# A change to a kernel

A Trainium2 kernel in raw Bass. Each change is traced through the code before it is run; then its result is given, and at the end why.

## The kernel

This version passes the check below. Parts that the changes do not touch are left out, as marked.

~~~python
import numpy as np
import concourse.bass as bass
from concourse import mybir
from contextlib import ExitStack
F32, F32R, BF16 = mybir.dt.float32, mybir.dt.float32r, mybir.dt.bfloat16
I32, U16 = mybir.dt.int32, mybir.dt.uint16
ACT = mybir.ActivationFunctionType
ALU = mybir.AluOpType
AX = mybir.AxisListType
B, S, C = 16, 128, 256
P = 128
CB = C // P
TOK = B * S
# ... lines 14 to 17 left out
CH, CD = 16, 8
NE0, NS0 = 8, 8
SEL, UPD = NE0 * NS0, NE0 * NS0
FW = SEL + UPD + NE0
HQ, HKV, HD = 16, 4, 16
G, D = 8, 128
UW = 4 * D
# ... lines 25 to 29 left out
E, I = 8, 512
# ... lines 31 to 46 left out
        self.eng, self.sem, self.base, self.n, self.i, self.per = eng, sem, 0, 0, None, 0
# ... lines 48 to 85 left out
def build(nc, io, stop=99):
    ctx = ExitStack()
    with ctx:
        held = []
        def sem(name):
            held.append(nc.alloc_semaphore(name=name))
            return held[-1]
# ... lines 93 to 97 left out
        def sbuf(c, name, shape, dt):
            return c.enter_context(nc.sbuf_tensor(name, shape, dt))
        X = sbuf(ctx, "X", [P, B, C], F32)
        XT = sbuf(ctx, "XT", [P, CB, TOK], F32)
        small = sbuf(ctx, "small", [P, NSMALL], F32)
        ident = sbuf(ctx, "ident", [P, P], F32)
# ... lines 104 to 145 left out
def norm_layer(tag, nc, io, sem, sbuf, X, XT, small, ident, ps, col, cols, from_channels=False,
# ... lines 147 to 149 left out
    ctx = ExitStack()
    HB = B // 2
    with ctx:
        st = stats if stats is not None else sbuf(ctx, tag + "_st", [P, B, 6], F32)
        total, diff, var, rstd, shift, power = (sbuf(ctx, f"{tag}_m{k}", [P, B], F32) for k in range(6))
        s_tok = sem(tag + "_tok")
        s_var = sem(tag + "_var")
        s_rstd = sem(tag + "_rstd")
# ... lines 158 to 162 left out
        s_cst = sem(tag + "_cst")
# ... lines 164 to 172 left out
        with nc.Block() as block:
# ... lines 174 to 191 left out
            def _(pe):
# ... lines 193 to 211 left out
                if back:
                    for tg in range(NTG):
                        half, odd = tg // 2, tg % 2
# ... lines 215 to 229 left out
            def _(act):
                def evacuate(tg):
                    for k in range(CB):
                        act.wait_ge(s_back, tg * 2 + k + 1)
                        out, bank = XT[:, k, tg * W512:(tg + 1) * W512], ps[tg * 2 + k][:, :]
                        if affine:
                            ins = act.activation(out, bank, ACT.Identity, bias=col(affine[1], k), scale=col(affine[0], k))
                        else:
                            ins = act.activation(out, bank, ACT.Copy)
# ... lines 239 to 259 left out
            def _(dve):
                link = Links(dve, s_link)
                def statistics(half):
                    if through:
                        dve.wait_ge(d_in[half], 16)
                    if stats is None:
                        for b in range(half * HB, half * HB + HB):
                            if from_channels and b % 2 == 0:
                                dve.wait_ge(s_tok, b // 2 + 1)
                            ins = dve.bn_stats(st[:, b, :], tile(b))
# ... lines 270 to 293 left out
    ctx = ExitStack()
# ... lines 295 to 360 left out
def conv_layer(ct, d_c, nc, io, sem, sbuf, X, XT, small, ident, ps, col, cols):
    ctx = ExitStack()
    with ctx:
# ... lines 364 to 366 left out
        kv = sbuf(ctx, "kv", [P, 2, CB, W512], F32)
        prod = sbuf(ctx, "prod", [P, CB, W512], F32)
        d_t = [sem(f"b_dt{k}") for k in range(4)]
        s_rev, s_tz, s_kv, s_mm, s_prod, s_red, s_add = (sem("b_" + n) for n in
                                                        ("rev", "tz", "kv", "mm", "prod", "red", "add"))
        HB = B // 2
# ... lines 373 to 377 left out
        with nc.Block() as block:
# ... lines 379 to 388 left out
            def _(pool):
# ... lines 390 to 394 left out
                def products(u):
                    if u.before(2):
                        pool.wait_ge(s_mm, u.n - 1)
                    half = (u.g % 2) * HB
                    for k in range(CB):
                        c = ct_v[:, k, half:half + HB, bass.ds(head(u) * CD, CD)]
                        ins = pool.tensor_tensor(kv[:, u.g % 2, k, :].rearrange("p (b j i) -> p b j i", j=CD, i=CD),
# ... lines 402 to 419 left out
            def _(dve):
# ... lines 421 to 427 left out
                def queries(u):
                    dve.wait_ge(s_mm, u.n + 1)
                    half = (u.g % 2) * HB
# ... lines 431 to 446 left out
def routed_layer(nc, io, sem, sbuf, X, XT, small, ident, ps, col, cols):
    ctx = ExitStack()
    with ctx:
# ... lines 450 to 453 left out
        cst = sbuf(ctx, "cst", [P, FW], F32)
        ones = sbuf(ctx, "c_ones", [P, P], F32)
        prio = sbuf(ctx, "prio", [P, NE0], F32)
        u_ = sbuf(ctx, "u_", [P, B, SEL + UPD], F32)
# ... lines 458 to 460 left out
        sc = sbuf(ctx, "sc", [P, B, NE0], F32)
# ... lines 462 to 471 left out
        s_one, s_pr, s_cm, s_cst, s_mm, s_u, s_z, s_ex, s_mk, s_t, s_te, s_o, s_x, s_link = (
# ... lines 473 to 475 left out
        with nc.Block() as block:
# ... lines 477 to 488 left out
            def _(pool):
                pool.memset(ones[:, :], 1.0)
                for n in range(NE0):
                    ins = pool.memset(prio[:, n:n + 1], float(NE0 - n))
# ... lines 493 to 526 left out
            def _(act):
                for b in range(B):
                    ins = act.activation(sq[:, b, :], X[:, b, :], ACT.Square, accum_out=xx[:, b:b + 1])
# ... lines 530 to 537 left out
            def _(dve):
# ... lines 539 to 552 left out
                for q in range(B // 2):
# ... lines 554 to 557 left out
                    ins = dve.tensor_copy(xm[:, 2 * q:2 * q + 2, :], bank[:, :, SEL + UPD:FW])
# ... lines 559 to 584 left out
                for h in range(2):
                    bs = slice(h * 8, h * 8 + 8)
                    ins = dve.tensor_tensor(mk[:, bs, 0:UPD].rearrange("p b (n s) -> p b n s", s=NS0),
# ... lines 588 to 596 left out
def causal_layer(row_stats, quant, nc, io, sem, sbuf, X, XT, small, ident, ps, col, cols):
    ctx = ExitStack()
    with ctx:
        QB = HQ // HKV
# ... lines 601 to 608 left out
        qt = sbuf(ctx, "qt_", [P, 2, QB * P], F32)
        kd = sbuf(ctx, "kd", [P, 2, HKV, P], F32)
        v = sbuf(ctx, "d_v", [P, 2, HKV, HD + 1], F32)
        neg = sbuf(ctx, "neg", [P, 2, HKV], F32)
        sb_ = sbuf(ctx, "sb_", [P, 2, HKV, P], F32)
        pt = sbuf(ctx, "pt_", [P, 2, HKV, P], F32)
        rec = sbuf(ctx, "rec", [P, QB, HKV], F32)
# ... lines 616 to 620 left out
        (s_cst, s_xs, s_mm, s_q, s_k, s_s, s_mx, s_sub, s_ex, s_tp, s_cp, s_c, s_rc, s_cn, s_ct, s_cc, s_o, s_x) = (
            sem("d_" + n) for n in ("cst", "xs", "mm", "q", "k", "s", "mx", "sub", "ex", "tp", "cp", "c", "rc", "cn",
                                    "ct", "cc", "o", "x"))
        bQ, bK, bS, bT, bC, bF = ps[0], ps[1], ps[2:4], ps[4:6], ps[6], ps[7]
        PEEL = 2
        PER = 2 * QB
        def batch(u):
            return u.b * 2 + u.g // QB
        with nc.Block() as block:
# ... lines 630 to 653 left out
            def _(pe):
# ... lines 655 to 676 left out
                def scores(u):
# ... lines 678 to 722 left out
            def _(act):
# ... lines 724 to 730 left out
                def queries(u):
# ... lines 732 to 738 left out
                def exps(u):
# ... lines 740 to 748 left out
                def context(u):
# ... lines 750 to 752 left out
                    act.wait_ge(s_o, batch(u) + 1)
                    act.activation(cxt[:, :, :], bF[:, 0:C].rearrange("p (k s) -> p k s", k=CB),
                                   ACT.Copy).then_inc(s_cc, 1)
# ... lines 756 to 766 left out
            def _(dve):
                dve.sem_inc(s_x, 1)
                quant.constants(dve, col, cols).then_inc(s_const, 1)
                dve.wait_ge(s_const, 1)
                dve.wait_ge(s_cst, 4)
# ... lines 772 to 783 left out
                def maxima(u):
                    dve.wait_ge(s_s, u.n + 1)
                    bank = bS[u.g % 2][:, :].rearrange("p (h k) -> p h k", h=HKV)
                    dve.tensor_reduce(neg[:, u.g % 2, :], bank, AX.X, ALU.max).then_inc(s_mx, 1)
                    dve.wait_ge(s_mx, u.n + 1)
                    if u.before(2):
                        dve.wait_ge(s_tp, u.n - 1)
                    dve.tensor_tensor(sb_[:, u.g % 2, :, :], bank,
                                      neg[:, u.g % 2, :].unsqueeze(2).to_broadcast([P, HKV, P]),
                                      ALU.subtract).then_inc(s_sub, 1)
                def normal(u):
# ... lines 795 to 799 left out
                    dve.reciprocal(rec[:, :, :], c[:, :, :, HD]).then_inc(s_rc, 1)
# ... lines 801 to 806 left out
                def residual(u):
# ... lines 808 to 810 left out
                    dve.wait_ge(s_o, b + 2)
                    x = X[:, bass.ds(b, 1), :].rearrange("p a c -> p (a c)")
                    dve.tensor_tensor(x, x, bF[:, C:2 * C], ALU.add).then_inc(s_x, 1)
                def statistics(u):
                    if u.g % QB == QB - 1:
                        b = batch(u)
                        dve.wait_ge(s_x, b + 2)
# ... lines 818 to 825 left out
                dve.wait_ge(s_x, B + 1)
class Weights:
# ... lines 828 to 855 left out
    def scale(self, act, w, i):
# ... lines 857 to 862 left out
        for a, z, j in parts:
            ins = act.activation(raw[:, a:z], raw[:, a:z], ACT.Copy, scale=self.quant.fold[:, j, k:k + 1])
        if parts:
            ins.then_inc(self.s_scl, 1)
        else:
            act.sem_inc(self.s_scl, 1)
    def sums(self, dve, w, i):
# ... lines 870 to 874 left out
        dve.tensor_reduce(mean, self.raw(w, i)[:, 0:heads * D].rearrange("p (h d) -> p h d", d=D), AX.X, ALU.add
                          ).then_inc(self.s_sum, 1)
        dve.wait_ge(self.s_sum, self.count(w, i))
        dve.tensor_scalar(mean, mean, -1.0 / D, None, ALU.mult).then_inc(self.s_avg, 1)
    def centre(self, dve, w, i):
        heads = self.heads(w, i)
        dve.wait_ge(self.s_avg, self.count(w, i))
        hd = self.raw(w, i)[:, 0:heads * D].rearrange("p (h d) -> p h d", d=D)
        dve.tensor_tensor(hd, hd, self.mean[:, 0:heads].unsqueeze(2).to_broadcast([P, heads, D]), ALU.add
                          ).then_inc(self.s_ctr, 1)
    def high(self, act, w, i):
        act.wait_ge(self.s_ctr, self.count(w, i))
        act.activation(self.quant.whi[:, w % 2, i // CB, i % CB, :], self.raw(w, i), ACT.Copy).then_inc(self.s_hi, 1)
    def low(self, pool, w, i):
        pool.wait_ge(self.s_hi, self.count(w, i))
        pool.tensor_tensor(self.quant.wlo[:, w % 2, i // CB, i % CB, :], self.raw(w, i),
                           self.quant.whi[:, w % 2, i // CB, i % CB, :].bitcast(F32), ALU.subtract).then_inc(self.s_lo, 1)
    def rows_high(self, act, w, i):
        act.wait_ge(self.d_p, 16 * (w - self.first) + 16)
        act.activation(self.quant.phi[:, w % 2, i, :, :], self.raw_rows(w, i), ACT.Copy).then_inc(self.s_phi, 1)
    def rows_low(self, pool, w, i):
        pool.wait_ge(self.s_phi, self.count(w, i, 2))
        pool.tensor_tensor(self.quant.plo[:, w % 2, i, :, :], self.raw_rows(w, i),
                           self.quant.phi[:, w % 2, i, :, :].bitcast(F32), ALU.subtract).then_inc(self.s_plo, 1)
class Quant:
    def __init__(self, ctx, sbuf):
        self.whi = sbuf(ctx, "whi", [P, 2, 2, CB, UW], F32R)
        self.wlo = sbuf(ctx, "wlo", [P, 2, 2, CB, UW], F32R)
# ... lines 903 to 909 left out
    def constants(self, dve, col, cols):
# ... lines 911 to 915 left out
        for h, names in enumerate((("qw", "qb", "kw", "kb"), ("qxw", "qxb", "kxw", "kxb"))):
            for j, name in enumerate(names):
                k = (float(D) ** -0.5 if j < 2 else 1.0) * (1.0 if j % 2 else float(D) ** 0.5)
                ins = dve.tensor_scalar(self.aff[:, h, j:j + 1], col(name), k, None, ALU.mult)
        return ins
# ... lines 921 to 923 left out
    ctx = ExitStack()
# ... lines 925 to 932 left out
def round_codes(ctx, xq, quant, nc, io, sem, sbuf, X, XT, small, ident, ps, col, cols):
# ... lines 934 to 938 left out
    p2 = sbuf(ctx, "p20", [P, 2, TOK], BF16)
# ... lines 940 to 942 left out
    s_y, s_clamp, s_power, s_magic, s_signs, s_z, s_acted, s_copied = (
        sem("e_" + n) for n in ("y", "clamp", "power", "magic", "signs", "z", "acted", "copied"))
# ... lines 945 to 948 left out
    with nc.Block() as block:
# ... lines 950 to 958 left out
        def _(pe):
            pe.wait_ge(s_signs, 4)
            for n in range(N):
                for q in range(TILES):
# ... lines 963 to 970 left out
                    pe.matmul(bank(n, q), minus[:, :], m[:, n % 2, at], start=False, stop=True).then_inc(s_z, 1)
        @block.scalar
        def _(act):
            def scaled(n):
                if n >= 3:
                    act.wait_ge(s_z, (n - 2) * TILES)
                act.activation(y[:, n % 3, :], XT[:, n % CB, :], ACT.Copy,
                               scale=quant.inv[:, n // CB, n % CB:n % CB + 1]).then_inc(s_y, 1)
            scaled(0)
            scaled(1)
            for n in range(N):
                if n + 2 < N:
                    scaled(n + 2)
                for q in range(BY_ACT):
                    act.wait_ge(s_z, n * TILES + q + 1)
                    act.activation(code(n, q), bank(n, q), ACT.Copy).then_inc(s_acted, 1)
            act.wait_ge(s_acted, N * BY_ACT)
        @block.vector
        def _(dve):
            halves = [slice(h * HALF, (h + 1) * HALF) for h in range(2)]
            def round_up(n):
                dve.wait_ge(s_y, n + 1)
                for h in halves:
                    dve.tensor_scalar(y[:, n % 3, h], y[:, n % 3, h], FP8_MAX, -FP8_MAX, ALU.min, ALU.max).then_inc(s_clamp, 1)
                for i, h in enumerate(halves):
                    dve.wait_ge(s_clamp, 2 * n + i + 1)
                    dve.tensor_scalar(p2[:, n % 2, h].bitcast(U16), y[:, n % 3, h].bitcast(U16), 0x7F80, None,
                                      ALU.bitwise_and).then_inc(s_power, 1)
                if n >= 2:
                    dve.wait_ge(s_z, (n - 1) * TILES)
                for i, h in enumerate(halves):
                    dve.wait_ge(s_power, 2 * n + i + 1)
                    dve.tensor_scalar(m[:, n % 2, h], p2[:, n % 2, h], FP8_MIN_NORMAL, ROUND, ALU.max, ALU.mult
                                      ).then_inc(s_magic, 1)
            def copied(n):
                for q in range(BY_ACT, TILES):
                    dve.wait_ge(s_z, n * TILES + q + 1)
# ... lines 1008 to 1014 left out
class Pair:
    def __init__(self, n):
        self.n, self.w, self.b = n, n // B, n % B
        self.cross, self.p = divmod(self.w, PAIRS)
        self.slot, self.par, self.place = self.w % 2, n % 2, n % 4
def in_steps(stages):
    units = 2 * PAIRS * B
    for step in range(units + max(lag for _, lag in stages)):
        for stage, lag in stages:
            if 0 <= step - lag < units:
                stage(Pair(step - lag))
def attention(xq, row_stats, quant, nc, io, sem, sbuf, X, XT, small, ident, ps, col, cols):
    ctx = ExitStack()
    QW = 2 * D
    HEADS = 4
    UNITS = 2 * PAIRS * B
    SELF = PAIRS * B
    KEYS, VALUES, CROSS = 1, 2, 3
    CHI, CLO = 0, 1
    invsm, aff, pscale = quant.invsm, quant.aff, quant.pscale
    whi, wlo, phi, plo = quant.whi, quant.wlo, quant.phi, quant.plo
    with ctx:
        weights = Weights("aw_", quant, 1, io, sem, sbuf, ctx)
        raw = sbuf(ctx, "raw_context", [P, 2, CB, S], F32)
        stat = sbuf(ctx, "stat", [P, 2, 18], F32)
# ... lines 1040 to 1050 stand in the diff
        tot = sbuf(ctx, "tot", [P, 2, HEADS], F32)
        rec = sbuf(ctx, "rec_", [P, 2, HEADS], F32)
        y = sbuf(ctx, "y", [P, 2, HEADS * S], BF16)
        m = sbuf(ctx, "m", [P, 2, HEADS * S], BF16)
# ... lines 1055 to 1064 stand in the diff
        def context(u, after):
            b = u.n - (SELF - B) - after
            return b if 0 <= b < B else None
        def piece(u, first, every, count):
            i, off = divmod(u.b - first, every)
            return i if u.w + 1 < 2 * PAIRS and off == 0 and 0 <= i < count else None
        with nc.Block() as block:
            @block.sync
            def _(sp):
                def load_weights(u):
                    if piece(u, 1, 1, 1) is not None:
                        weights.load(sp, u.w + 1)
                        weights.load_rows(sp, u.w + 1)
                def load_context(u):
                    b = context(u, 1)
                    if b is None:
                        return
                    if b >= 2:
                        sp.wait_ge(s_clo, b - 1)
                    sp.dma_start(raw[:, b % 2, :, :], io["ctxT"].rearrange("(k p) n -> p k n", p=P)[
                        :, :, b * S:(b + 1) * S]).then_inc(d_c[b % 2], 16)
# ... lines 1086 to 1092 stand in the diff
                    if u.w and u.b == 0:
                        pe.wait_ge(weights.s_lo, weights.count(u.w, CB - 1))
                    x = columns(CROSS if u.cross else 0, u.b)
                    for k in range(CB):
                        pe.matmul(bQ[:, :], x[:, k, :], whi[:, u.slot, 0, k, :], start=(k == 0), stop=False)
                        mm = pe.matmul(bQ[:, :], x[:, k, :], wlo[:, u.slot, 0, k, :], start=False, stop=(k == CB - 1))
                    mm.then_inc(s_q, 1)
# ... lines 1100 to 1105 stand in the diff
                        if u.p == 0:
                            pe.wait_ge(s_clo, u.b + 1)
                        hi, lo = columns(CHI, u.b), columns(CLO, u.b)
                        for k in range(CB):
                            pe.matmul(bKV[:, :], hi[:, k, :], whi[:, u.slot, 1, k, :], start=(k == 0), stop=False)
                            pe.matmul(bKV[:, :], hi[:, k, :], wlo[:, u.slot, 1, k, :], start=False, stop=False)
                            mm = pe.matmul(bKV[:, :], lo[:, k, :], whi[:, u.slot, 1, k, :], start=False, stop=(k == CB - 1))
                    else:
                        for a, e, j in ((0, QW, KEYS), (QW, UW, VALUES)):
                            x = columns(j, u.b)
                            for k in range(CB):
                                pe.matmul(bKV[:, a:e], x[:, k, :], whi[:, u.slot, 1, k, a:e], start=(k == 0), stop=False)
                                mm = pe.matmul(bKV[:, a:e], x[:, k, :], wlo[:, u.slot, 1, k, a:e], start=False,
                                               stop=(k == CB - 1))
                    mm.then_inc(s_kv, 1)
                def turn_q(u):
                    pe.wait_ge(s_qn, u.n + 1)
                    if u.n >= 1:
                        pe.wait_ge(s_qt, u.n)
                    for h in range(HEADS):
                        mm = pe.transpose(bTQ[:, h * S:(h + 1) * S], qn[:, u.par, h, :], ident[:, :])
                    mm.then_inc(s_tq, 1)
                def turn_k(u):
                    pe.wait_ge(s_kvn, u.n + 1)
# ... lines 1130 to 1136 stand in the diff
                    pe.wait_ge(s_kt, u.n + 1)
                    if u.n >= 1:
                        pe.wait_ge(s_ex, u.n)
                    for h in range(HEADS):
                        mm = pe.matmul(bS[:, h * S:(h + 1) * S], qkt[:, u.par, h, :], qkt[:, u.par, HEADS + h // 2, :],
                                       start=True, stop=True)
                    mm.then_inc(s_sc, 1)
# ... lines 1144 to 1160 stand in the diff
                    if u.n >= 1:
                        pe.wait_ge(s_x, u.n)
                    if u.w and u.b == 0:
                        pe.wait_ge(weights.s_plo, weights.count(u.w, 1, 2))
                    for h in range(HEADS):
                        for part in (phi, plo):
# ... lines 1167 to 1174 stand in the diff
                    b = context(u, 3)
                    if b is None:
                        return
                    act.wait_ge(d_c[b % 2], 16 * (b // 2) + 16)
                    act.wait_ge(s_kv, SELF - B + b + 1)
                    act.activation(columns(CHI, b), raw[:, b % 2, :, :], ACT.Copy).then_inc(s_chi, 1)
                def prepare(u):
                    i = piece(u, 3, 1, PIECES)
                    if i is not None:
                        weights.scale(act, u.w + 1, i)
                    i = piece(u, 7, 2, PIECES)
                    if i is not None:
                        if u.w:
                            act.wait_ge(s_kv, u.w * B)
                        weights.high(act, u.w + 1, i)
                    i = piece(u, 10, 2, 2)
                    if i is not None:
                        if u.w:
                            act.wait_ge(s_w, u.w * B)
                        weights.rows_high(act, u.w + 1, i)
                def turned_q(u):
                    act.wait_ge(s_tq, u.n + 1)
                    if u.n >= 2:
                        act.wait_ge(s_sc, u.n - 1)
                    a = aff[:, u.cross, :]
                    act.activation(qkt[:, u.par, 0:HEADS, :], bTQ[:, :].rearrange("p (h s) -> p h s", h=HEADS),
                                   ACT.Identity, bias=a[:, 1:2], scale=a[:, 0:1]).then_inc(s_qt, 1)
                def turned_k(u):
                    act.wait_ge(s_tk, u.n + 1)
                    if u.n >= 2:
                        act.wait_ge(s_sc, u.n - 1)
# ... lines 1206 to 1211 stand in the diff
                        act.wait_ge(s_tp, u.n - 1)
                    for h in range(HEADS):
                        ins = act.activation(pr[:, u.par, h, :], bS[:, h * S:(h + 1) * S], ACT.Exp,
                                             bias=neg[:, u.par, h:h + 1], accum_out=tot[:, u.par, h:h + 1])
                    ins.then_inc(s_ex, 1)
                def turned_p(u):
# ... lines 1218 to 1224 stand in the diff
                        act.wait_ge(s_t, u.n - 1)
                    for h in range(HEADS):
                        head = HEADS * u.w + h
# ... lines 1228 to 1240 stand in the diff
                        return
                    pool.wait_ge(s_chi, b + 1)
                    pool.tensor_tensor(columns(CLO, b), raw[:, b % 2, :, :], columns(CHI, b).bitcast(F32),
                                       ALU.subtract).then_inc(s_clo, 1)
                def prepare(u):
                    i = piece(u, 7, 2, PIECES)
                    if i is not None:
                        if u.w:
                            pool.wait_ge(s_kv, u.w * B)
                        weights.low(pool, u.w + 1, i)
                    i = piece(u, 10, 2, 2)
                    if i is not None:
                        if u.w:
                            pool.wait_ge(s_w, u.w * B)
# ... lines 1255 to 1267 stand in the diff
                                       rec[:, u.par, :].unsqueeze(2).to_broadcast([P, HEADS, S]), ALU.mult).then_inc(s_pn, 1)
                def rounded(u):
                    pool.wait_ge(s_t, u.n + 1)
# ... lines 1271 to 1303 stand in the diff
                        dve.wait_ge(s_ex, u.n - 1)
                    dve.tensor_reduce(neg[:, u.par, :], bS[:, :].rearrange("p (h s) -> p h s", h=HEADS),
                                      AX.X, ALU.max, negate=True).then_inc(s_neg, 1)
                def reciprocals(u):
                    dve.wait_ge(s_ex, u.n + 1)
                    if u.n >= 2:
                        dve.wait_ge(s_pn, u.n - 1)
                    dve.reciprocal(rec[:, u.par, :], tot[:, u.par, :]).then_inc(s_rec, 1)
                def clamp(u):
                    dve.wait_ge(s_y, u.n + 1)
                    dve.tensor_scalar(y[:, u.par, :], y[:, u.par, :], FP8_MAX, -FP8_MAX, ALU.min, ALU.max).then_inc(s_yc, 1)
                def power(u):
                    dve.wait_ge(s_yc, u.n + 1)
                    if u.n >= 2:
                        dve.wait_ge(s_z, u.n - 1)
                    dve.tensor_scalar(m[:, u.par, :].bitcast(U16), y[:, u.par, :].bitcast(U16), 0x7F80, None,
                                      ALU.bitwise_and).then_inc(s_p2, 1)
                def magic(u):
                    dve.wait_ge(s_p2, u.n + 1)
                    dve.tensor_scalar(m[:, u.par, :], m[:, u.par, :], FP8_MIN_NORMAL, ROUND, ALU.max, ALU.mult).then_inc(s_m, 1)
                def rounding(u):
                    dve.wait_ge(s_m, u.n + 1)
                    dve.tensor_tensor(t[:, u.par, :], y[:, u.par, :], m[:, u.par, :], ALU.add).then_inc(s_t, 1)
                def residual(u):
                    dve.wait_ge(s_w, u.n + 1)
                    dve.scalar_tensor_tensor(X[:, u.b, :], bW[:, 0:C], pscale[:, 0:1], X[:, u.b, :], ALU.mult, ALU.add
                                             ).then_inc(s_x, 1)
                    if u.w == 2 * PAIRS - 1:
                        dve.wait_ge(s_x, u.n + 1)
                        dve.bn_stats(row_stats[:, u.b, :], X[:, u.b, :])
                def prepare(u):
                    i = piece(u, 5, 2, PIECES)
                    if i is not None:
                        weights.sums(dve, u.w + 1, i)
# ... lines 1338 to 1345 stand in the diff
        self.gate = sbuf(ctx, "moe_gate", [P, CB, E], F32)
        self.low = sbuf(ctx, "w_low", [P, 2, E, 2 * I], F32R)
        self.high = sbuf(ctx, "w_high", [P, 2, E, 2 * I], F32R)
        self.w2 = sbuf(ctx, "w2", [P, E, 2 * I], F32)
        self.up_loaded = nc.alloc_semaphore(name="experts_up_loaded")
        self.w2_loaded = nc.alloc_semaphore(name="experts_w2_loaded")
    def load_up(self, sp, io, experts):
        for e in experts:
            for i, name in enumerate(("w1", "w3")):
# ... lines 1355 to 1362 left out
def moe_layer(experts, nc, io, sem, sbuf, X, XT, small, ident, ps, col, cols):
    ctx = ExitStack()
# ... lines 1365 to 1369 left out
    with ctx:
        spare = XT[:, :, :].rearrange("p k n -> p (k n)")
        HB = B // 2
        taken = HB * ROW
        xrow = [spare[:, 0:taken].rearrange("p (b c) -> p b c", b=HB),
                sbuf(ctx, "f_xrow", [P, HB, ROW], F32)[:, :, :]]
        buf = []
        for n, inner in ((B, E),) * 7 + ((E, B), (1, E * B), (1, P), (1, P), (NT + 1, E)):
            buf.append(spare[:, taken:taken + n * inner].rearrange("p (b e) -> p b e", e=inner))
            taken += n * inner
        lg, ex, p_, one, two, mask, pos, count, all_ones, tri, ones, past = buf
        all_ones, tri, ones = all_ones[:, 0, :], tri[:, 0, :], ones[:, 0, :]
        h, ht = (spare[:, i * 2 * I:(i + 1) * 2 * I].rearrange("p (b c) -> p b c", b=2) for i in range(2))
# ... lines 1383 to 1404 left out
        (s_hi, s_lo, s_xh, s_cst, s_row, s_xrow, s_th, s_d, s_ex, s_mask, s_cnt, s_rows, s_own, s_xt, s_xe, s_up, s_si, s_mu, s_ht,
         s_he, s_y, s_wr, s_wt, s_ye, s_go, s_link) = (sem("f_" + n) for n in (
             "hi", "lo", "xh", "cst", "row", "xrow", "th", "d", "ex", "mask", "cnt", "rows", "own", "xt", "xe", "up", "si", "mu",
             "ht", "he", "y", "wr", "wt", "ye", "go", "link"))
        bX, bU, bH, bY = ps[0], (ps[1:3], ps[3:5]), ps[5], ps[6:8]
        PER, PEEL = 3, 2
        TURN_X, UP, DOWN, ADD = 2, 3, 4, 5
        def slot(u):
            return u.b_par * PER + u.g
        with nc.Block() as block:
# ... lines 1415 to 1428 left out
            def _(pe):
                pe.wait_ge(s_cst, 4)
# ... lines 1431 to 1444 left out
                def turn_x(u):
# ... lines 1446 to 1448 left out
                    for k in range(CB):
                        mm = pe.transpose(bX[:, k * P:(k + 1) * P], xin[:, slot(u), k * P:(k + 1) * P], ident[:, :])
# ... lines 1451 to 1465 left out
                def turn_h(u):
# ... lines 1467 to 1469 left out
                    for j in range(IB):
                        mm = pe.transpose(bH[:, j * P:(j + 1) * P], h[:, slot(u) % 2, j * P:(j + 1) * P], ident[:, :])
                    mm.then_inc(s_ht, 1)
                def down(u):
                    place = (u.g + DOWN) % PER
                    if u.peeled and u.n == NT - 1 and place == 0:
                        place = PER
# ... lines 1477 to 1479 left out
                    for j in range(IB):
                        mm = pe.matmul(bY[slot(u) % 2][:, 0:C], ht[:, slot(u) % 2, j * P:(j + 1) * P],
                                       w2[:, bass.ds(expert[place], 1), j * C:(j + 1) * C], start=(j == 0), stop=(j == IB - 1))
                    mm.then_inc(s_y, 1)
                skewed(pe, NT // PER, PER, [(load_experts, UP), (turn_h, DOWN), (turn_x, TURN_X), (up, UP), (down, DOWN)], PEEL)
            @block.scalar
            def _(act):
# ... lines 1487 to 1489 left out
                act.activation(ex[:, :, :], p_[:, :, :], ACT.Exp, scale=SOFTCAP).then_inc(s_ex, 1)
                for b in range(B):
                    act.activation(xrow[b // HB][:, b % HB, 0:C], X[:, b, :], ACT.Copy).then_inc(s_xrow, 1)
                act.wait_ge(d_init, 16)
                act.wait_ge(experts.up_loaded, 16 * 2 * E)
                for e in range(0, E, PIECE):
                    for i in range(2):
                        act.activation(high[:, i, e:e + PIECE, :], low[:, i, e:e + PIECE, :].bitcast(F32), ACT.Copy
                                       ).then_inc(s_hi, 1)
                def turned_x(u):
# ... lines 1500 to 1502 left out
                    act.activation(xhi[:, slot(u) % 2, :], bX[:, 0:C], ACT.Copy).then_inc(s_xh, 1)
# ... lines 1504 to 1508 left out
                def turned_h(u):
                    act.wait_ge(s_ht, u.n + 1)
                    if u.before(2):
                        act.wait_ge(s_y, u.n - 1)
                    act.activation(ht[:, slot(u) % 2, :], bH[:, :], ACT.Copy).then_inc(s_he, 1)
                skewed(act, NT // PER, PER, [(turned_h, DOWN), (turned_x, TURN_X), (silu, UP)], PEEL)
            @block.gpsimd
            def _(pool):
# ... lines 1517 to 1522 left out
                for n in range(E):
                    ins = pool.memset(prio[:, n:n + 1], float(E - n))
                ins.then_inc(s_cst, 1)
                pool.memset(ones[:, :], 1.0).then_inc(s_cst, 1)
                pool.memset(tri[:, :], 1.0).then_inc(s_cst, 1)
                pool.wait_ge(s_cst, 3)
                pool.affine_select(out=tri[:, :], in_=tri[:, :], compare_op=ALU.is_ge, fill=0.0,
                                   base=-1, pattern=[[1, P]], channel_multiplier=-1).then_inc(s_cst, 1)
# ... lines 1531 to 1551 left out
            def _(dve):
# ... lines 1553 to 1558 left out
                dve.wait_ge(s_cst, 1)
                dve.wait_ge(s_row, 2)
                link(dve.tensor_reduce(mx[:, :], lg[:, :, :], AX.X, ALU.max))
                dve.tensor_tensor(p_[:, :, :], lg[:, :, :], over(mx[:, :]), ALU.subtract).then_inc(s_d, 1)
                dve.wait_ge(s_ex, 1)
# ... lines 1564 to 1575 left out
                dve.tensor_tensor(mask[:, :, :], one[:, :, :], two[:, :, :], ALU.add).then_inc(s_mask, 1)
# ... lines 1577 to 1607 left out
                for e in range(0, E, PIECE):
                    for i in range(2):
                        dve.wait_ge(s_hi, e // PIECE * 2 + i + 1)
                        dve.tensor_tensor(low[:, i, e:e + PIECE, :], low[:, i, e:e + PIECE, :].bitcast(F32),
                                          high[:, i, e:e + PIECE, :].bitcast(F32), ALU.subtract).then_inc(s_lo, 1)
# ... lines 1613 to 1631 left out
                def result(u):
                    dve.wait_ge(s_wt, u.n + 1)
                    dve.wait_ge(s_y, u.n + 1)
# ... lines 1635 to 1639 left out
def _launch_arrays(i):
# ... lines 1641 to 1654 left out
    ctx = a["ctx_2048"].reshape(TOK, C)
# ... lines 1656 to 1664 left out
    QB, PAD = HQ // HKV, P // HKV
# ... lines 1666 to 1674 left out
    kv = a[n + "w_kv_x"].reshape(2, G * D, C)
# ... lines 1676 to 1695 left out
~~~

## The check

Each version is built for the chip and then run in the instruction-level simulator with its race detector on. The run must end, and the outputs must be finite and agree with the reference within bounds. A version can fail by a data race, a semaphore race, a deadlock, NaN or inf, wrong values, a read of memory that it has not written, or a refusal by the build. The simulator fills memory that was never written with NaN and refuses most reads of bytes that still belong to an earlier tile.

## Change 1, to the kernel above

~~~diff
--- before.py
+++ after.py
@@ -1040,11 +1040,14 @@
         var = sbuf(ctx, "var", [P, 2, 6], F32)
         half = sbuf(ctx, "half", [P, 6], F32)
         deps = sbuf(ctx, "deps", [P, 6], F32)
-        rstd = sbuf(ctx, "rstd", [P, 2, 8], F32)
+        rstd = sbuf(ctx, "rstd", [P, 2, 6], F32)
         spare = XT[:, :, :].rearrange("p k n -> p (k n)")
         qn = spare[:, 0:2 * UW].rearrange("p (i h d) -> p i h d", i=2, h=HEADS)
-        kvn = spare[:, 2 * UW:6 * UW].rearrange("p (i h d) -> p i h d", i=4, h=HEADS)
-        pt = spare[:, 6 * UW:8 * UW].rearrange("p (i n) -> p i n", i=2)
+        kn = spare[:, 2 * UW:3 * UW].rearrange("p (i h d) -> p i h d", i=2, h=2)
+        vhi = sbuf(ctx, "vhi", [P, 4, 2, D], F32R)
+        vlo = sbuf(ctx, "vlo", [P, 4, 2, D], F32R)
+        pthi = sbuf(ctx, "pthi", [P, 2, HEADS * S], F32R)
+        ptlo = sbuf(ctx, "ptlo", [P, 2, HEADS * S], F32R)
         qkt = sbuf(ctx, "qkt", [P, 2, HEADS + 2, S], F32)
         neg = sbuf(ctx, "neg_", [P, 2, HEADS], F32)
         pr = sbuf(ctx, "pr_", [P, 2, HEADS, S], F32)
@@ -1055,10 +1058,10 @@
         t = sbuf(ctx, "t", [P, 2, HEADS * S], F32)
         z = sbuf(ctx, "z", [P, 2, HEADS * S], F32R)
         d_c = [sem(f"u_dc{k}") for k in range(2)]
-        names = ("cst", "chi", "clo", "q", "kv", "stat", "var", "rstd", "qn", "kvn", "tq", "tk", "qt", "kt", "sc", "neg",
-                 "ex", "rec", "pn", "tp", "pt", "o", "y", "yc", "p2", "m", "t", "z", "w", "x")
-        (s_cst, s_chi, s_clo, s_q, s_kv, s_stat, s_var, s_rstd, s_qn, s_kvn, s_tq, s_tk, s_qt, s_kt, s_sc, s_neg,
-         s_ex, s_rec, s_pn, s_tp, s_pt, s_o, s_y, s_yc, s_p2, s_m, s_t, s_z, s_w, s_x) = (sem(f"u_{n}") for n in names)
+        names = ("cst", "chi", "clo", "q", "kv", "stat", "kstat", "var", "rstd", "qn", "kvn", "tq", "tk", "qt", "kt", "sc", "neg",
+                 "ex", "rec", "pn", "tp", "pt", "ptl", "vh", "vl", "o", "y", "yc", "p2", "m", "t", "z", "w", "x")
+        (s_cst, s_chi, s_clo, s_q, s_kv, s_stat, s_kstat, s_var, s_rstd, s_qn, s_kvn, s_tq, s_tk, s_qt, s_kt, s_sc, s_neg,
+         s_ex, s_rec, s_pn, s_tp, s_pt, s_ptl, s_vh, s_vl, s_o, s_y, s_yc, s_p2, s_m, s_t, s_z, s_w, s_x) = (sem(f"u_{n}") for n in names)
         bQ, bKV, bTQ, bTK, bS, bR, bO, bW = ps
         def columns(j, b):
             return xq[:, j, :, b * S:(b + 1) * S]
@@ -1086,7 +1089,7 @@
                 in_steps([(load_weights, 0), (load_context, 0)])
             @block.tensor
             def _(pe):
-                pe.wait_ge(s_cst, 3)
+                pe.wait_ge(s_cst, 2)
                 def queries(u):
                     if u.n >= 1:
                         pe.wait_ge(s_qn, u.n)
@@ -1100,6 +1103,7 @@
                 def keys_values(u):
                     if u.n >= 1:
                         pe.wait_ge(s_kvn, u.n)
+                        pe.wait_ge(s_vl, u.n)
                     if u.w and u.b == 0:
                         pe.wait_ge(weights.s_lo, weights.count(u.w, PIECES - 1))
                     if u.cross:
@@ -1130,7 +1134,7 @@
                     if u.n >= 1:
                         pe.wait_ge(s_kt, u.n)
                     for h in range(2):
-                        mm = pe.transpose(bTK[:, h * S:(h + 1) * S], kvn[:, u.place, h, :], ident[:, :])
+                        mm = pe.transpose(bTK[:, h * S:(h + 1) * S], kn[:, u.par, h, :], ident[:, :])
                     mm.then_inc(s_tk, 1)
                 def scores(u):
                     pe.wait_ge(s_qt, u.n + 1)
@@ -1144,17 +1148,20 @@
                 def turn_p(u):
                     pe.wait_ge(s_pn, u.n + 1)
                     if u.n >= 1:
-                        pe.wait_ge(s_pt, u.n)
+                        pe.wait_ge(s_ptl, u.n)
                     for h in range(HEADS):
                         mm = pe.transpose(bR[:, h * S:(h + 1) * S], pr[:, u.par, h, :], ident[:, :])
                     mm.then_inc(s_tp, 1)
                 def values(u):
-                    pe.wait_ge(s_pt, u.n + 1)
+                    pe.wait_ge(s_ptl, u.n + 1)
+                    pe.wait_ge(s_vl, u.n + 1)
                     if u.n >= 1:
                         pe.wait_ge(s_y, u.n)
                     for w in range(2):
                         two = slice(w * 2 * S, (w + 1) * 2 * S)
-                        mm = pe.matmul(bO[:, two], kvn[:, u.place, 2 + w, :], pt[:, u.par, two], start=True, stop=True)
+                        pe.matmul(bO[:, two], vhi[:, u.place, w, :], pthi[:, u.par, two], start=True, stop=False)
+                        pe.matmul(bO[:, two], vhi[:, u.place, w, :], ptlo[:, u.par, two], start=False, stop=False)
+                        mm = pe.matmul(bO[:, two], vlo[:, u.place, w, :], pthi[:, u.par, two], start=False, stop=True)
                     mm.then_inc(s_o, 1)
                 def output(u):
                     pe.wait_ge(s_z, u.n + 1)
@@ -1167,8 +1174,8 @@
                             mm = pe.matmul(bW[:, 0:C], z[:, u.par, h * S:(h + 1) * S], part[:, u.slot, h // 2, h % 2, :],
                                            start=(h == 0 and part is phi), stop=(h == HEADS - 1 and part is plo))
                     mm.then_inc(s_w, 1)
-                in_steps([(queries, 0), (keys_values, 0), (turn_p, 3), (turn_q, 1), (output, 5), (turn_k, 1), (values, 3),
-                          (scores, 1)])
+                in_steps([(output, 6), (values, 4), (scores, 2), (keys_values, 0), (queries, 0), (turn_p, 3), (turn_k, 1),
+                          (turn_q, 1)])
             @block.scalar
             def _(act):
                 def context_high(u):
@@ -1206,6 +1213,12 @@
                     a = aff[:, u.cross, :]
                     act.activation(qkt[:, u.par, HEADS:HEADS + 2, :], bTK[:, 0:2 * S].rearrange("p (h s) -> p h s", h=2),
                                    ACT.Identity, bias=a[:, 3:4], scale=a[:, 2:3]).then_inc(s_kt, 1)
+                def values_high(u):
+                    act.wait_ge(s_kstat, u.n + 1)
+                    if u.n >= 4:
+                        act.wait_ge(s_o, u.n - 3)
+                    act.activation(vhi[:, u.place, :, :], bKV[:, QW:UW].rearrange("p (h d) -> p h d", h=2), ACT.Copy
+                                   ).then_inc(s_vh, 1)
                 def exps(u):
                     act.wait_ge(s_neg, u.n + 1)
                     if u.n >= 2:
@@ -1218,7 +1231,7 @@
                     act.wait_ge(s_tp, u.n + 1)
                     if u.n >= 2:
                         act.wait_ge(s_o, u.n - 1)
-                    act.activation(pt[:, u.par, :], bR[:, :], ACT.Copy).then_inc(s_pt, 1)
+                    act.activation(pthi[:, u.par, :], bR[:, :], ACT.Copy).then_inc(s_pt, 1)
                 def scaled(u):
                     act.wait_ge(s_o, u.n + 1)
                     if u.n >= 2:
@@ -1228,13 +1241,13 @@
                         ins = act.activation(y[:, u.par, h * S:(h + 1) * S], bO[:, h * S:(h + 1) * S], ACT.Copy,
                                              scale=invsm[:, head:head + 1])
                     ins.then_inc(s_y, 1)
-                in_steps([(turned_q, 2), (turned_k, 2), (prepare, 0), (context_high, 0), (scaled, 4), (exps, 2), (turned_p, 3)])
+                in_steps([(turned_k, 1), (values_high, 0), (turned_q, 1), (scaled, 3), (prepare, 0), (context_high, 0),
+                          (exps, 1), (turned_p, 2)])
             @block.gpsimd
             def _(pool):
                 pool.memset(half[:, :], -0.5).then_inc(s_cst, 1)
-                pool.memset(rstd[:, :, :], 1.0).then_inc(s_cst, 1)
                 pool.memset(deps[:, :], D * LN_EPS).then_inc(s_cst, 1)
-                pool.wait_ge(s_cst, 3)
+                pool.wait_ge(s_cst, 2)
                 def context_low(u):
                     b = context(u, 4)
                     if b is None:
@@ -1255,13 +1268,14 @@
                         weights.rows_low(pool, u.w + 1, i)
                 def deviation(u):
                     pool.wait_ge(s_stat, u.n + 1)
+                    pool.wait_ge(s_kstat, u.n + 1)
                     v = var[:, u.par, :]
                     pool.tensor_tensor(v, stat[:, u.par, 2:18:3], deps[:, :], ALU.add).then_inc(s_var, 1)
                     pool.wait_ge(s_var, u.n + 1)
                     if u.n >= 2:
                         pool.wait_ge(s_qn, u.n - 1)
                         pool.wait_ge(s_kvn, u.n - 1)
-                    pool.tensor_tensor(rstd[:, u.par, 0:6], v, half[:, :], ALU.pow).then_inc(s_rstd, 1)
+                    pool.tensor_tensor(rstd[:, u.par, :], v, half[:, :], ALU.pow).then_inc(s_rstd, 1)
                 def normalise(u):
                     pool.wait_ge(s_rec, u.n + 1)
                     pool.tensor_tensor(pr[:, u.par, :, :], pr[:, u.par, :, :],
@@ -1271,33 +1285,46 @@
                     if u.n >= 2:
                         pool.wait_ge(s_w, u.n - 1)
                     pool.tensor_tensor(z[:, u.par, :], t[:, u.par, :], m[:, u.par, :], ALU.subtract).then_inc(s_z, 1)
-                in_steps([(rounded, 5), (deviation, 0), (prepare, 0), (context_low, 0), (normalise, 2)])
+                in_steps([(prepare, 1), (context_low, 1), (normalise, 3), (rounded, 5), (deviation, 0)])
             @block.vector
             def _(dve):
-                dve.wait_ge(s_cst, 3)
+                dve.wait_ge(s_cst, 2)
                 def query_statistics(u):
                     dve.wait_ge(s_q, u.n + 1)
                     if u.n >= 2:
                         dve.wait_ge(s_var, u.n - 1)
                     for h in range(2):
                         two = bQ[:, h * QW:(h + 1) * QW].rearrange("p (h d) -> p d h", h=2)
-                        dve.bn_stats(stat[:, u.par, 6 * h:6 * h + 6], two)
+                        ins = dve.bn_stats(stat[:, u.par, 6 * h:6 * h + 6], two)
+                    ins.then_inc(s_stat, 1)
                 def key_statistics(u):
                     dve.wait_ge(s_kv, u.n + 1)
+                    if u.n >= 2:
+                        dve.wait_ge(s_var, u.n - 1)
                     two = bKV[:, 0:QW].rearrange("p (h d) -> p d h", h=2)
-                    dve.bn_stats(stat[:, u.par, 12:18], two).then_inc(s_stat, 1)
+                    dve.bn_stats(stat[:, u.par, 12:18], two).then_inc(s_kstat, 1)
                 def apply_q(u):
                     dve.wait_ge(s_rstd, u.n + 1)
                     if u.n >= 2:
                         dve.wait_ge(s_tq, u.n - 1)
                     dve.tensor_tensor(qn[:, u.par, :, :], bQ[:, :].rearrange("p (h d) -> p h d", h=HEADS),
                                       rstd[:, u.par, 0:4].unsqueeze(2).to_broadcast([P, HEADS, D]), ALU.mult).then_inc(s_qn, 1)
-                def apply_kv(u):
+                def apply_k(u):
                     dve.wait_ge(s_rstd, u.n + 1)
-                    if u.n >= 4:
-                        dve.wait_ge(s_o, u.n - 3)
-                    dve.tensor_tensor(kvn[:, u.place, :, :], bKV[:, :].rearrange("p (h d) -> p h d", h=HEADS),
-                                      rstd[:, u.par, 4:8].unsqueeze(2).to_broadcast([P, HEADS, D]), ALU.mult).then_inc(s_kvn, 1)
+                    dve.wait_ge(s_vh, u.n + 1)
+                    if u.n >= 2:
+                        dve.wait_ge(s_tk, u.n - 1)
+                    dve.tensor_tensor(kn[:, u.par, :, :], bKV[:, 0:QW].rearrange("p (h d) -> p h d", h=2),
+                                      rstd[:, u.par, 4:6].unsqueeze(2).to_broadcast([P, 2, D]), ALU.mult).then_inc(s_kvn, 1)
+                def values_low(u):
+                    dve.wait_ge(s_vh, u.n + 1)
+                    dve.tensor_tensor(vlo[:, u.place, :, :], bKV[:, QW:UW].rearrange("p (h d) -> p h d", h=2),
+                                      vhi[:, u.place, :, :].bitcast(F32), ALU.subtract).then_inc(s_vl, 1)
+                def turned_p_low(u):
+                    dve.wait_ge(s_pt, u.n + 1)
+                    if u.n >= 2:
+                        dve.wait_ge(s_o, u.n - 1)
+                    dve.tensor_tensor(ptlo[:, u.par, :], bR[:, :], pthi[:, u.par, :].bitcast(F32), ALU.subtract).then_inc(s_ptl, 1)
                 def maxima(u):
                     dve.wait_ge(s_sc, u.n + 1)
                     if u.n >= 2:
@@ -1338,8 +1365,9 @@
                     i = piece(u, 6, 2, PIECES)
                     if i is not None:
                         weights.centre(dve, u.w + 1, i)
-                in_steps([(apply_kv, 1), (maxima, 2), (query_statistics, 0), (clamp, 4), (key_statistics, 0), (power, 4),
-                          (magic, 4), (reciprocals, 2), (rounding, 4), (residual, 5), (prepare, 0), (apply_q, 0)])
+                in_steps([(values_low, 1), (apply_k, 1), (apply_q, 1), (maxima, 2), (residual, 6), (key_statistics, 0),
+                          (clamp, 4), (power, 4), (query_statistics, 0), (magic, 4), (reciprocals, 2), (turned_p_low, 3),
+                          (rounding, 4), (prepare, 0)])
                 dve.wait_ge(s_x, UNITS)
 class Experts:
     def __init__(self, ctx, sbuf, nc):
~~~

### Trace

1. Hunks in order.
 - `rstd` shrinks to 6 columns. `kvn` and `pt` leave the XT spare. `kn` takes `2*UW:3*UW`. `vhi`, `vlo`, `pthi` and `ptlo` are new F32R tensors.
 - Semaphores kstat, ptl, vh and vl are added; the `s_cst` target drops from 3 to 2.
 - PE: `keys_values` gains a `s_vl` wait, `turn_k` reads `kn`, `turn_p` waits on `s_ptl`, and `values` runs three matmuls per half. The stage order is new.
 - ACT: `values_high` is added, `turned_p` writes `pthi`, and the lags change.
 - Pool: the `rstd` memset goes, `deviation` waits on two statistics semaphores, and the order changes.
 - DVE: the statistics increments are split, `apply_k`, `values_low` and `turned_p_low` replace `apply_kv`, and the order changes.

2. Names and shapes. `names` holds 34 strings and the unpacking has 34 targets in the same order, with ptl, vh, vl between pt and o. With UW = 512, `kn` is [P,2,2,128], so `kn[:, u.par, h, :]` is a 128x128 transpose input. `stat[:, u.par, 2:18:3]` gives columns 2,5,8,11,14,17: six values, matching the six columns of `rstd`, `var`, `half` and `deps`. `apply_q` uses 0:4 and `apply_k` 4:6. The former ones in 6:8 have no reader, so the lost memset leaves no unwritten read.

3. Space. Each new tensor is 4096 bytes per partition, 16 KiB together. Visible large tensors: X 16, XT 16, xq about 64 from its indexing, whi+wlo 32, phi+plo about 16, raw weights about 12, context 2, qkt 6, pr 4, y and m 4, t and z 8, so about 180 KiB before and 196 after. The Trainium skill's SBUF page gives about 208 KiB usable. Some sizes are left out, so a full total cannot be formed; the part that shows fits.

4. Operands. `vhi` is written by ACT from PSUM and `vlo` by DVE with one PSUM and one SBUF input, within the PSUM page's limit of one PSUM tensor input for VectorE. Pool touches no PSUM. All three products in `values` have F32R on both sides, output 256 columns, inside one bank. The second half's `start=True` clears bank bits only after the first half's group has finished; nothing later accumulates on the first half.

5. Is bKV read by ACT and DVE together? The PSUM page makes even two reads a collision. For unit n: `key_statistics` waits `s_kv >= n+1`; `values_high` waits `s_kstat >= n+1`; `values_low` and `apply_k` both wait `s_vh >= n+1`. So DVE, ACT, DVE come in sequence. `keys_values(n+1)` waits `s_kvn` and `s_vl` at n+1, after both DVE reads. For bR the chain is `s_tp`, `s_pt`, `s_ptl`, then the next `turn_p`. Both banks are serial.

6. Slot reuse. `values_high(4)` writes place 0 and waits `s_o >= 1`, which is `values(0)`; that had waited `s_vl >= 1`, so the DVE read of `vhi` is over too. `values_low(4)` inherits this through `s_vh >= 5`. `turned_p(2)` waits `s_o >= 1`, covering both `values(0)` and, through its `s_ptl` wait, the DVE read of `pthi`. `ptlo` has its own `s_o` wait. `kn` slot 0 at n=2 waits `s_tk >= 1`. `stat` halves each wait `s_var >= n-1`. `rstd` at n=2 waits `s_qn` and `s_kvn` at 1.

7. Does splitting the statistics lose an order? `s_stat` is now on the second query `bn_stats`, `s_kstat` on the key one, and `deviation` waits both. The first query `bn_stats` has no increment of its own, but the second follows it on DVE, whose queue the skill calls strict FIFO. Every writer has a covering increment.

8. Queries now come after `keys_values` on PE. Does `context_high`, writing column 0 after `s_kv >= SELF - B + b + 1`, overtake `queries(SELF-B+b)` reading column 0? At that call u.n = SELF-B+b+3 = m. Earlier in the same ACT step, `turned_q(m-1)` waited `s_tq >= m`; that transpose needed `s_qn >= m`, hence `s_rstd`, `s_stat` and `s_q >= m`. So `queries(m-3)` had finished. The weaker direct wait is covered by the ACT order. `context_low` follows through `s_chi`.

9. Same question for `weights.high` overwriting `whi[..., 0, ...]` after only `s_kv >= u.w * B`. It runs at b = 7 or later, after `turned_q` of unit w*B+6, so `queries(w*B-1)` is long complete. `low` on Pool waits `s_hi`. The row weights wait `s_w >= u.w * B`, and output is their only visible reader.

10. Deadlock, start. Step 0: PE issues `keys_values(0)` and `queries(0)`; DVE runs both statistics; ACT runs `values_high(0)`; Pool runs `deviation(0)`. Step 1: DVE does `values_low(0)`, `apply_k(0)`, `apply_q(0)`; PE can then issue `keys_values(1)` and `queries(1)`, and later `turn_k(0)` and `turn_q(0)`. ACT step 1 takes `turned_k(0)`, `values_high(1)`, `turned_q(0)`, then stops in `exps(0)` until `maxima(0)` in DVE step 2. That needs PE `scores(0)` in step 2, which needs only the two turned results already given and precedes `keys_values(2)`.

11. Middle step n. PE `output(n-6)` needs `rounded(n-6)`, Pool step n-1. `values(n-4)` needs `turned_p_low(n-4)`, DVE n-1. `scores(n-2)` needs `turned_q(n-2)`, ACT n-1, before `scaled(n-4)` there. `scaled(n-4)` in ACT n-1 waits for PE n's `values(n-4)`, which comes before anything that needs it. `exps(n-2)` needs `maxima(n-2)` early in DVE n. Then `clamp(n-4)` and `reciprocals(n-2)` can proceed. Pool step n's `normalise(n-3)` needs `reciprocals(n-3)` of DVE n-1, so PE `turn_p(n-3)`, ACT `turned_p(n-3)` and DVE `turned_p_low(n-3)` follow. `deviation(n)`, last on Pool, needs statistics issued before that. No circular edge arises.

12. Back edges of that step: `power(n-4)` waits `rounded(n-6)`, Pool n-1; `rounded(n-5)` waits `output(n-7)`, PE n-1; `values_high(n)` waits `values(n-4)`, PE n. Weight work: `centre` at b=6+2i ends DVE one step before `high` at 7+2i; Pool's `prepare` lags one more and stands first. Pool then reaches `normalise`, which PE needs later. In the tail the lag of each engine covers its own last unit, and `residual` at lag 6 takes `output` at lag 6 to `s_x = UNITS`.

13. Values. `vhi*pthi + vhi*ptlo + vlo*pthi` drops only low times low, the split already used for cross keys. Values formerly were scaled by 1.0, so the result is the same up to a tiny rounding; a rare flipped FP8 code is the only numerical exposure.

14. Weighing: no fault was found. The riskiest access is `values_high` reading bKV beside DVE, closed by `s_kstat` before it and `dve.wait_ge(s_vh, u.n + 1)` after. Residual doubt lies in unseen space and in the changed rounding. The forecast is a pass.

Verdict before the run: it passes the check (chance of passing: 84 in 100).

### Result

The version passed the check. It also gave the right result on a Trainium2 chip.

## Why change 1 passed

A near version failed with a data race:

~~~text
PsumBankConflict: PSUM bank conflict (core 0): Activation READ(ps1) and the earlier DVE READ(ps1) both use PSUM bank 1, partitions 0-31, and nothing orders them: the earlier instruction is DVE instruction #770 and engine Activation is only synchronized with DVE instructions through #769.
Prior Instruction I-16300 : DVE BNStats wait:S[u_kv]>=1 out=[dt.float32@stat_set+12:[[36, 128], [1, 6]]] in=[dt.float32@ps1_set:[[512, 128], [1, 128], [128, 2]]]  update:S[u_stat]++1
Current Instruction I-11450 : ACT Activation wait:S[u_kv]>=1 out=[dt.float32r@vhi_set:[[1024, 128], [1, 256]]] in=[dt.float32@ps1_set+256:[[512, 128], [1, 256]], 0, 1, 0] func=ActivationFunctionType.Copy  update:S[u_vh]++1
~~~

From that version to this one (the hunks that bear on the fault; 4 others are left out):

~~~diff
--- before.py
+++ after.py
@@ -1059,7 +1059,7 @@
         z = sbuf(ctx, "z", [P, 2, HEADS * S], F32R)
         d_c = [sem(f"u_dc{k}") for k in range(2)]
-        names = ("cst", "chi", "clo", "q", "kv", "stat", "var", "rstd", "qn", "kvn", "tq", "tk", "qt", "kt", "sc", "neg",
+        names = ("cst", "chi", "clo", "q", "kv", "stat", "kstat", "var", "rstd", "qn", "kvn", "tq", "tk", "qt", "kt", "sc", "neg",
                  "ex", "rec", "pn", "tp", "pt", "ptl", "vh", "vl", "o", "y", "yc", "p2", "m", "t", "z", "w", "x")
-        (s_cst, s_chi, s_clo, s_q, s_kv, s_stat, s_var, s_rstd, s_qn, s_kvn, s_tq, s_tk, s_qt, s_kt, s_sc, s_neg,
+        (s_cst, s_chi, s_clo, s_q, s_kv, s_stat, s_kstat, s_var, s_rstd, s_qn, s_kvn, s_tq, s_tk, s_qt, s_kt, s_sc, s_neg,
          s_ex, s_rec, s_pn, s_tp, s_pt, s_ptl, s_vh, s_vl, s_o, s_y, s_yc, s_p2, s_m, s_t, s_z, s_w, s_x) = (sem(f"u_{n}") for n in names)
         bQ, bKV, bTQ, bTK, bS, bR, bO, bW = ps
@@ -1215,5 +1215,5 @@
                                    ACT.Identity, bias=a[:, 3:4], scale=a[:, 2:3]).then_inc(s_kt, 1)
                 def values_high(u):
-                    act.wait_ge(s_kv, u.n + 1)
+                    act.wait_ge(s_kstat, u.n + 1)
                     if u.n >= 4:
                         act.wait_ge(s_o, u.n - 3)
@@ -1269,4 +1269,5 @@
                 def deviation(u):
                     pool.wait_ge(s_stat, u.n + 1)
+                    pool.wait_ge(s_kstat, u.n + 1)
                     v = var[:, u.par, :]
                     pool.tensor_tensor(v, stat[:, u.par, 2:18:3], deps[:, :], ALU.add).then_inc(s_var, 1)
@@ -1295,9 +1296,12 @@
                     for h in range(2):
                         two = bQ[:, h * QW:(h + 1) * QW].rearrange("p (h d) -> p d h", h=2)
-                        dve.bn_stats(stat[:, u.par, 6 * h:6 * h + 6], two)
+                        ins = dve.bn_stats(stat[:, u.par, 6 * h:6 * h + 6], two)
+                    ins.then_inc(s_stat, 1)
                 def key_statistics(u):
                     dve.wait_ge(s_kv, u.n + 1)
+                    if u.n >= 2:
+                        dve.wait_ge(s_var, u.n - 1)
                     two = bKV[:, 0:QW].rearrange("p (h d) -> p d h", h=2)
-                    dve.bn_stats(stat[:, u.par, 12:18], two).then_inc(s_stat, 1)
+                    dve.bn_stats(stat[:, u.par, 12:18], two).then_inc(s_kstat, 1)
                 def apply_q(u):
                     dve.wait_ge(s_rstd, u.n + 1)
@@ -1308,4 +1312,5 @@
                 def apply_k(u):
                     dve.wait_ge(s_rstd, u.n + 1)
+                    dve.wait_ge(s_vh, u.n + 1)
                     if u.n >= 2:
                         dve.wait_ge(s_tk, u.n - 1)
~~~

The easiest place to break was bank `bKV`, which DVE and ACT both read. `key_statistics` and `apply_k` read its first half, while `values_high` and `values_low` read the second. The PSUM page states the deciding rule: two engines on one bank and quadrant collide even when both only read, at any columns. The message enforces the same rule.

In the near version both the `bn_stats` (I-16300) and `values_high` (I-11450) waited only on `u_kv>=1`, so after `keys_values` either could run beside the other. That `bn_stats` raised `s_stat`, and nothing in `values_high` waited for it.

Here `key_statistics` raises its own `s_kstat`, and `act.wait_ge(s_kstat, u.n + 1)` holds ACT until the statistics read has completed. On the other side, `dve.wait_ge(s_vh, u.n + 1)` in `values_low` and in `apply_k` holds DVE until the ACT read has completed. The next `keys_values` waits on `s_kvn` and `s_vl`. The readers therefore follow one another as DVE, ACT, DVE, and only then does PE write. `deviation` waits on both statistics semaphores, so the split loses no order.

The trace in hindsight. The forecast was right. Step 5 decided it: it names the PSUM rule and the chain `s_kstat`, `s_vh`, then `s_kvn` and `s_vl`; step 14 ranks that same access as the riskiest. One clause, in step 9, is false; it did not bear on the outcome. Recounted: 34 names and 34 targets, 4096 bytes for each new tensor, 180 KiB as the sum of the listed terms, and lags that put `turned_q(n-2)` before `scaled(n-4)` in one ACT step.

Step 3 rested on left-out allocations, its 12 KiB for raw weights among them. Step 9 called `output` the only visible reader of the row weights, but `rows_low` on Pool also reads `phi`; the slip is harmless, because the first `output` of each w after 0 waits on `weights.s_plo`, so `s_w` covers that read too. The pass settles the doubts over space and over changed rounding for this check; the chip run also gave the right result.

To carry over. When a change gives a second engine a read of a PSUM bank that another engine already reads, check that one reader's wait covers the other reader's completion, directly or through a chain of waits, and not merely the matmul that filled the bank.
